# A change to a kernel

A Trainium2 kernel in raw Bass. Each change is traced through the code before it is run; then its result is given, and at the end why.

## The inputs

The reference program's inputs, by name, type and shape:

~~~text
x: float32 [128, 64, 128]
ctx_1024: float32 [128, 64, 128]
itok_BxS_0_4095: int32 [128, 64]
itok_BxS_0_511: int32 [128, 64]
L0_xattn_Wq: float32 [128, 128]
L0_xattn_bq: float32 [128]
L0_xattn_Wk: float32 [128, 128]
L0_xattn_bk: float32 [128]
L0_xattn_Wv: float32 [128, 128]
L0_xattn_bv: float32 [128]
L0_xattn_Wo: float32 [128, 128]
L0_xattn_bo: float32 [128]
L0_ffn_w1: float32 [512, 128]
L0_ffn_b1: float32 [512]
L0_ffn_w2: float32 [128, 512]
L0_ffn_b2: float32 [128]
L1_xattn_Wq: float32 [128, 128]
L1_xattn_bq: float32 [128]
L1_xattn_Wk: float32 [128, 128]
L1_xattn_bk: float32 [128]
L1_xattn_Wv: float32 [128, 128]
L1_xattn_bv: float32 [128]
L1_xattn_Wo: float32 [128, 128]
L1_xattn_bo: float32 [128]
L1_ffn_sim_matrix: float32 [128, 16]
L1_ffn_gates: float32 [16]
L1_ffn_q_proj: float32 [16, 128, 128]
L1_ffn_k_proj: float32 [16, 128, 128]
L1_ffn_v_proj: float32 [16, 128, 128]
L1_ffn_o_proj: float32 [16, 128, 128]
L2_xattn_Wq: float32 [128, 128]
L2_xattn_Wkv: float32 [16, 128]
L2_xattn_Wc: float32 [128, 128]
L2_ffn_attn_nw: float32 [128]
L2_ffn_attn_nb: float32 [128]
L2_ffn_wg: float32 [128, 8]
L2_ffn_inter_w: float32 [8, 128, 512]
L2_ffn_inter_b: float32 [8, 512]
L2_ffn_output_w: float32 [8, 512, 128]
L2_ffn_output_b: float32 [8, 128]
L2_ffn_res_inter_w: float32 [128, 512]
L2_ffn_res_inter_b: float32 [512]
L2_ffn_res_output_w: float32 [512, 128]
L2_ffn_res_output_b: float32 [128]
L2_ffn_res_coef: float32 [128, 2]
L3_xattn_kv_pos_ids: int32 [64]
L3_xattn_Wq: float32 [128, 128]
L3_xattn_Wkv: float32 [128, 256]
L3_xattn_Wo: float32 [128, 128]
L3_ffn_W_in: float32 [128, 512]
L3_ffn_b_in: float32 [512]
L3_ffn_W_out: float32 [512, 128]
L3_ffn_b_out: float32 [128]
~~~

## The kernel

This version passes the check below. Parts that the changes do not touch are left out, as marked.

~~~python
from contextlib import ExitStack
from collections import namedtuple
import concourse.bass as bass
import numpy as np
from concourse import mybir
ALU = mybir.AluOpType
ACT = mybir.ActivationFunctionType
AX_X = mybir.AxisListType.X
F32 = mybir.dt.float32
BF16 = mybir.dt.bfloat16
I32 = mybir.dt.int32
P = 128
D = 128
S = 64
H = 16
HD = D // H
TG = 4
GT = TG * P
SG = GT // S
LANES = 2
INV = 5
# ... lines 22 to 35 left out
    def did(self, ins):
        ins.then_inc(self.sem, 1)
        self.n += 1
        return self.n
    def wait(self, n=None):
        n = self.n if n is None else n
        self.eng.wait_ge(self.sem, n if self.i is None else self.per * self.i + n)
    def close(self):
        assert self.i is None or self.per == self.n, f"a round has {self.n} steps, not {self.per}"
def wait(eng, sem, value):
    if not isinstance(value, int) or value > 0:
        eng.wait_ge(sem, value)
def settle(eng, k):
    eng.sem_inc(k.settled, 1)
def pipeline(eng, count, parts, unroll=2, behind=2):
# ... lines 51 to 71 left out
def sems(nc, ctx, phase, names):
    s = namedtuple("Semaphores", names)(*(nc.alloc_semaphore(f"{phase}_{n}") for n in names.split()))
    def give_back():
        nc.clear_and_free_semaphores(list(s))
        nc.all_engine_barrier()
    ctx.callback(give_back)
    return s
# ... lines 79 to 89 left out
        last = dve.tensor_scalar(h[:, j, :], k.x[:, t, :], k.mv[:, t, 0:1], k.rstd[:, bass.ds(t, 1)],
                                 ALU.subtract, ALU.mult)
# ... lines 92 to 103 left out
        last = dve.bn_aggr(k.mvn[:, u, j, :], k.bn6[:, u, j, :])
# ... lines 105 to 116 left out
def x_update_dve(dve, k, s, g, par, y, tiles=TG):
    wait(dve, s.x_done, g - 1)
    wait(dve, s.xb_ready, g + 1)
    y(k.xn[:, par, 0:tiles])
    dve.wait_ge(s.xn_ready, g + 1)
    stats_of_xn(dve, k, s, g, par, tiles)
def stats_of_xn(dve, k, s, g, par, tiles):
    chain = Chain(dve, s.stats_chain, g, tiles)
# ... lines 125 to 129 left out
        last = dve.bn_aggr(k.mvn[:, par, j, :], k.bn6[:, par, j, :])
    last.then_inc(s.stats_ready, 1)
def xb_pool(pool, k, s, g, par, row=None, tiles=TG):
    wait(pool, s.xn_ready, g - 1)
    settle(pool, k)
    x = k.x[:, bass.ds(tiles * g, tiles), :]
    if row is None:
        pool.tensor_copy(k.xb[:, par, 0:tiles], x).then_inc(s.xb_ready, 1)
    else:
        pool.tensor_tensor(k.xb[:, par, 0:tiles], x, row[:, :].unsqueeze(1).to_broadcast([P, tiles, D]),
                           ALU.add).then_inc(s.xb_ready, 1)
def x_copy_pool(pool, k, s, g, par, tiles=TG):
    pool.wait_ge(s.xn_ready, g + 1)
    settle(pool, k)
    pool.tensor_copy(k.x[:, bass.ds(tiles * g, tiles), :], k.xn[:, par, 0:tiles])
    pool.wait_ge(s.stats_ready, g + 1)
    settle(pool, k)
    pool.tensor_copy(k.mv[:, bass.ds(tiles * g, tiles), :], k.mvn[:, par, 0:tiles]).then_inc(s.x_done, 1)
def four_transposes(pe, k, out, src):
    for j in range(TG):
        last = pe.transpose(out[:, P * j:P * j + P], src[:, j, :], k.ident[:, :])
    return last
def phase_start(nc, k):
    with ExitStack() as ctx:
# ... lines 154 to 157 left out
        bn6 = ctx.enter_context(nc.sbuf_tensor("start_bn6", [P, k.NT, 6], F32))
# ... lines 159 to 186 left out
def phase_l0_attention(nc, k):
    d = k.dram
    with ExitStack() as ctx:
        def sb(name, shape, dt=F32):
            return ctx.enter_context(nc.sbuf_tensor(f"l0a_{name}", shape, dt))
# ... lines 192 to 195 left out
        bv = sb("bv", [P, 1])
# ... lines 197 to 207 left out
        oT = sb("oT", [P, LANES, GT])
        ps = k.psum
# ... lines 210 to 343 left out
def quantise_rows(dve, chain, q, h, scal, mean):
    amax, r, inv, rec = scal[:, 0, :], scal[:, 1, :], scal[:, INV, :], scal[:, 6, :]
# ... lines 346 to 355 left out
def phase_l0_ffn(nc, k):
    d = k.dram
    FC = F0 // P
    with ExitStack() as ctx:
        def sb(name, shape, dt=F32):
            return ctx.enter_context(nc.sbuf_tensor(f"l0f_{name}", shape, dt))
# ... lines 362 to 380 left out
        half = sb("half", [P, TG])
        ps = k.psum
# ... lines 383 to 424 left out
        def _(act):
# ... lines 426 to 441 left out
            def copy_q2T(g, par):
                act.wait_ge(s.q2T_psum, g + 1)
                wait(act, s.y_psum, g - 1)
# ... lines 445 to 449 left out
        def _(pool):
            pool.wait_ge(s.weights, 16 * 4)
            pool.memset(half[:, :], -0.5).then_inc(s.half_ready, 1)
            pool.wait_ge(s.half_ready, 1)
            def rms2(g, par):
# ... lines 455 to 459 left out
                pool.tensor_tensor(scal[:, par, 4, :], scal[:, par, 3, :], half[:, :], ALU.pow).then_inc(s.rms2_ready, 1)
# ... lines 461 to 463 left out
        def _(dve):
# ... lines 465 to 467 left out
            chain.wait(chain.did(dve.tensor_tensor(rms[:, :], rms[:, :], k.mv[:, :, 1], ALU.mult)))
            dve.tensor_scalar(rms[:, :], rms[:, :], 1e-5, None, ALU.add).then_inc(s.rms_var, 1)
            dve.wait_ge(s.weights, 16 * 4)
            for n, (w, wq, count) in enumerate(((w1f[:, :], w1[:, :], F0 * D), (w2f[:, :], w2[:, :, :].rearrange("p c n -> p (c n)"), F0 * D))):
                dve.tensor_reduce(wsum[:, n:n + 1], w, AX_X, ALU.add, apply_absolute_value=True).then_inc(s.w_part, 1)
# ... lines 473 to 475 left out
                chain.wait(chain.did(dve.reciprocal(inverse, mean)))
                chain.wait(chain.did(dve.tensor_scalar(w, w, inverse, ROUND, ALU.mult, ALU.add)))
                chain.wait(chain.did(dve.tensor_scalar(w, w, ROUND, 1.0, ALU.subtract, ALU.min)))
                dve.tensor_scalar(wq, w, -1.0, None, ALU.max).then_inc(s.w_ready, 1)
            dve.wait_ge(s.rms_std, 1)
            dve.reciprocal(rms[:, :], rms[:, :]).then_inc(s.rms_ready, 1)
            dve.wait_ge(s.rms_ready, 1)
            def quantise_x(g, par):
                chain = Chain(dve, s.a_chain, g, TG + 12)
                wait(dve, s.q_ready, g)
# ... lines 486 to 492 left out
                chain.wait(chain.did(dve.tensor_reduce(scal1[:, par, 0, :], h[:, :, :], AX_X, ALU.max, apply_absolute_value=True)))
                wait(dve, s.qT_psum, g - 1)
                quantise_rows(dve, chain, q[:, par], h[:, :, :], scal1[:, par], wsum[:, 2:3]).then_inc(s.q_ready, 1)
                chain.close()
            def bias(g, par):
# ... lines 498 to 512 left out
                chain.close()
            def new_x(g, par):
                dve.wait_ge(s.y_psum, g + 1)
                def scaled(xn):
                    for j in range(TG):
                        last = dve.scalar_tensor_tensor(out=xn[:, j, :], in0=ps[7][:, D * j:D * j + D], scalar=scal[:, par, INV, j:j + 1],
                                                        in1=k.xb[:, par, j, :], op0=ALU.mult, op1=ALU.add)
# ... lines 520 to 569 stand in the diff
                    settle(pool, k)
                    pool.tensor_copy(
                        vbd[64 * p:64 * p + 64, par].rearrange("p b (a e) (f n) -> p (b a) (e f) n", e=2, f=2)[:, :, 0:4:3, HD * p:HD * p + HD],
# ... lines 573 to 691 stand in the diff
        def sb(name, shape, dt=F32):
            return ctx.enter_context(nc.sbuf_tensor(f"l1p_{name}", shape, dt))
# ... lines 694 to 699 stand in the diff
        ps = k.psum
        block = ctx.enter_context(nc.Block())
        @block.sync
        def _(sp):
            for n, name in enumerate("qkv"):
# ... lines 705 to 710 stand in the diff
                for copy in range(2):
                    sp.dma_start(ctx2[:, par, :, copy, :], k.dram["ctxT"][:, bass.ds(g * GT, GT)].rearrange("c (q n) -> c q n", n=S))\
                        .then_inc(s.ctx_loaded, 16)
# ... lines 714 to 720 stand in the diff
                four_transposes(pe, k, ps[par], h[:, par]).then_inc(s.hT_psum, 1)
            def keys(g, par):
                pe.wait_ge(s.ctx_loaded, 32 * (g + 1))
                wait(pe, s.k_ready, g - 1)
                pe.matmul(ps[4 + par][:, :], w[:, 1, :], ctx2[:, par, :, 0, :], start=True, stop=True).then_inc(s.k_psum, 1)
                wait(pe, s.v_ready, g)
                for q in range(SG):
                    last = pe.matmul(ps[6 + q // 4][:, D * (q % 4):D * (q % 4) + D], ctx2[:, par, q], w[:, 2, :],
                                     start=True, stop=True)
                last.then_inc(s.v_psum, 1)
            def queries(g, par):
                pe.wait_ge(s.hT_ready, g + 1)
                wait(pe, s.q_ready, g - 1)
                pe.matmul(ps[2 + par][:, :], w[:, 0, :], hT[:, par, :], start=True, stop=True).then_inc(s.q_psum, 1)
            pipeline(pe, k.NG, [(0, turn), (0, keys), (1, queries)])
# ... lines 736 to 742 stand in the diff
                act.copy(hT[:, par, :], ps[par]).then_inc(s.hT_ready, 1)
            def store_k(g, par):
                act.wait_ge(s.k_psum, g + 1)
                settle(act, k)
                act.activation(r.kT[:, bass.ds(GT * g, GT)], ps[4 + par], ACT.Identity, bias=bqk[:, 1:2]).then_inc(s.k_ready, 1)
            def store_q(g, par):
                act.wait_ge(s.q_psum, g + 1)
                settle(act, k)
                act.activation(r.qT[:, bass.ds(GT * g, GT)], ps[2 + par], ACT.Identity, bias=bqk[:, 0:1]).then_inc(s.q_ready, 1)
            pipeline(act, k.NG, [(0, copy_hT), (0, store_k), (1, store_q)])
# ... lines 753 to 771 stand in the diff
    chain.wait(chain.did(dve.tensor_tensor(w.hot, z, w.top.unsqueeze(2).to_broadcast(shape), ALU.is_equal)))
    chain.wait(chain.did(dve.tensor_tensor(w.hot, w.hot, count.unsqueeze(1).to_broadcast(shape), ALU.mult)))
    chain.wait(chain.did(dve.tensor_reduce(w.index, w.hot, AX_X, ALU.min)))
    chain.wait(chain.did(dve.tensor_tensor(w.hot, count.unsqueeze(1).to_broadcast(shape),
                                           w.index.unsqueeze(2).to_broadcast(shape), ALU.is_equal)))
def phase_l1_ffn(nc, k):
    E = 16
    PARTS = 3
    with ExitStack() as ctx:
        def sb(name, shape, dt=F32):
            return ctx.enter_context(nc.sbuf_tensor(f"l1f_{name}", shape, dt))
        s = sems(nc, ctx, "l1f", X_SEMS + "weights w_chain sim_sums sim_root sigmoid norm_var norm_std h_ready hT_psum hT_ready "
# ... lines 784 to 803 left out
        prob = sb("prob", [P, TG, P])
        c1 = sb("c1", [P, 3, TG])
        pT = sb("pT", [P, TG, P])
        aoT = sb("aoT", [P, 2, GT])
        yT = sb("yT", [P, TG, P])
        ps = k.psum
        psb0 = ps[0].bitcast(BF16)
        block = ctx.enter_context(nc.Block())
        first_top, first_index, count_top, rec, second_top = range(5)
        @block.sync
        def _(sp):
            for n, name in enumerate("qkvo"):
                sp.dma_start(w[:, n], k.dram[f"L1_ffn_{name}_proj"]).then_inc(s.weights, 16)
            sp.dma_start(sim[:, 0, :], k.dram["L1_ffn_sim_matrix"]).then_inc(s.weights, 16)
            sp.dma_start(gates[:, :], k.dram["L1_ffn_gates"]).then_inc(s.weights, 16)
            sp.dma_start(self32[:, :, :].rearrange("p e n -> p (e n)"), k.dram["selector"]).then_inc(s.weights, 16)
# ... lines 820 to 824 left out
        def _(pe):
# ... lines 826 to 828 left out
            def turn(g, m):
                pe.wait_ge(s.h_ready, g + 1)
                wait(pe, s.xn_ready, g - 3)
                wait(pe, s.rwT_ready, g)
                four_transposes(pe, k, ps[0], h).then_inc(s.hT_psum, 1)
# ... lines 834 to 863 left out
            def score(g, m):
                pe.wait_ge(s.q_copied, g + 1)
                wait(pe, s.ao_ready, g)
                pe.matmul(ps[1], k.identb[:, :], k.causal2b[:, :], start=True, stop=False, skip_group_check=True)
                for j in range(TG):
                    last = pe.matmul(ps[1][:, P * j:P * j + P], qT[:, P * j:P * j + P], kT[:, P * j:P * j + P],
                                     start=False, stop=True, skip_group_check=True)
                last.then_inc(s.score_psum, 1)
# ... lines 872 to 874 left out
            def weigh(g, m):
                pe.wait_ge(s.pT_ready, g + 1)
                pe.wait_ge(s.v_copied, g + 1)
                for j in range(TG):
                    last = pe.matmul(ps[1][:, P * j:P * j + P], v[:, m % 2, j, :], pT[:, j, :], start=True, stop=True)
                last.then_inc(s.ao_psum, 1)
# ... lines 881 to 899 left out
        def _(act):
# ... lines 901 to 923 left out
            def exp(g, m):
                act.wait_ge(s.c_ready, g + 1)
                act.activation(prob[:, :, :], prob[:, :, :], ACT.Exp, scale=float(D) ** -0.5).then_inc(s.exp_ready, 1)
            def copy_pT(g, m):
                act.wait_ge(s.pT_psum, g + 1)
                act.copy(pT[:, :, :].rearrange("p t n -> p (t n)"), ps[1]).then_inc(s.pT_ready, 1)
# ... lines 930 to 940 left out
        def _(dve):
# ... lines 942 to 1015 left out
            def centre(g, m):
                dve.wait_ge(s.score_psum, g + 1)
                sc = ps[1].rearrange("p (t n) -> p t n", n=P)
                dve.tensor_reduce(c1[:, 0, :], sc, AX_X, ALU.max).then_inc(s.c_chain, 1)
                dve.wait_ge(s.c_chain, 3 * g + 1)
                dve.tensor_tensor(prob[:, :, :], sc, c1[:, 0, :].unsqueeze(2).to_broadcast([P, TG, P]), ALU.subtract)\
                    .then_inc(s.c_ready, 1)
            def normalise(g, m):
                dve.wait_ge(s.exp_ready, g + 1)
                dve.tensor_reduce(c1[:, 1, :], prob[:, :, :], AX_X, ALU.add).then_inc(s.c_chain, 1)
                dve.wait_ge(s.c_chain, 3 * g + 2)
                dve.reciprocal(c1[:, 2, :], c1[:, 1, :]).then_inc(s.c_chain, 1)
                dve.wait_ge(s.c_chain, 3 * g + 3)
                dve.tensor_tensor(prob[:, :, :], prob[:, :, :], c1[:, 2, :].unsqueeze(2).to_broadcast([P, TG, P]), ALU.mult)\
                    .then_inc(s.p_ready, 1)
# ... lines 1031 to 1035 left out
            def new_x(g, m):
                dve.wait_ge(s.yt_psum, g + 1)
                def add(xn):
                    dve.tensor_tensor(xn, k.xb[:, m % 2], ps[0].rearrange("p (t c) -> p t c", c=D), ALU.add).then_inc(s.xn_ready, 1)
                x_update_dve(dve, k, s, g, m % 2, add)
            pipeline(dve, k.NG, [(0, norm), (2, centre), (0, first_gate), (1, weigh_x), (2, normalise), (3, weigh_ao), (3, new_x)], unroll=4)
def l2_projections(nc, k, r):
    with ExitStack() as ctx:
        def sb(name, shape, dt=F32):
            return ctx.enter_context(nc.sbuf_tensor(f"l2p_{name}", shape, dt))
# ... lines 1046 to 1055 left out
        top = sb("top", [P, 2, TG])
        hotT = sb("hotT", [P, SG, 2, S])
        ps = k.psum
# ... lines 1059 to 1069 left out
        def _(pe):
            pe.wait_ge(s.weights, 16 * 2)
            def turn(g, m):
                pe.wait_ge(s.h_ready, g + 1)
                wait(pe, s.hT_ready, g)
                four_transposes(pe, k, ps[0], h).then_inc(s.hT_psum, 1)
# ... lines 1076 to 1095 left out
            def score(g, m):
# ... lines 1097 to 1104 left out
            def project(g, m):
                wait(pe, s.kvw_ready, g)
                for j in range(TG):
                    last = pe.matmul(ps[4 + j // 2][:, 2 * D * (j % 2):2 * D * (j % 2) + 2 * D], ctxT[:, m, P * j:P * j + P], wkv[:, :],
                                     start=True, stop=True)
                last.then_inc(s.kvw_psum, 1)
# ... lines 1111 to 1171 left out
def l3_projections(nc, k, r):
    NP = k.NT + 1
    with ExitStack() as ctx:
        def sb(name, shape, dt=F32):
            return ctx.enter_context(nc.sbuf_tensor(f"l3p_{name}", shape, dt))
# ... lines 1177 to 1194 left out
        ps = k.psum
# ... lines 1196 to 1209 left out
        def _(pe):
            pe.wait_ge(s.weights, 16 * 5)
            def turn(g, m):
                pe.wait_ge(s.h_ready, g + 1)
                wait(pe, s.hT_ready, g)
                wait(pe, s.q_stored, g - 2)
                four_transposes(pe, k, ps[0], h).then_inc(s.hT_psum, 1)
# ... lines 1217 to 1221 left out
            def project(g, m):
# ... lines 1223 to 1243 left out
        def _(act):
# ... lines 1245 to 1252 left out
            def store_k(g, m):
                act.wait_ge(s.kT_psum, g + 1)
                settle(act, k)
                act.copy(r.kT[:, bass.ds(GT * g, GT)], ps[1]).then_inc(s.k_stored, 1)
            def store_q(g, m):
                act.wait_ge(s.qT_psum, g + 1)
                settle(act, k)
                act.copy(r.qT[:, bass.ds(GT * g, GT)], ps[0]).then_inc(s.q_stored, 1)
            pipeline(act, k.NG, [(0, copy_hT), (2, store_k), (2, store_q)])
        @block.vector
        def _(dve):
# ... lines 1264 to 1317 left out
            def store_v(g, m):
                dve.wait_ge(s.v_psum, g + 1)
                store_v2(dve, k, r, g).then_inc(s.v_stored, 1)
            pipeline(dve, k.NG, [(0, norm), (1, rope_k), (1, rope_q), (1, store_v)])
def l3_masks(nc, k, r, masks):
    with ExitStack() as ctx:
        s = sems(nc, ctx, "l3m", "chain")
# ... lines 1325 to 1328 left out
        def _(dve):
            chain = Chain(dve, s.chain)
            chain.wait(chain.did(dve.tensor_tensor(away[:, :, :], k.count64.unsqueeze(1).to_broadcast([P, k.NT, S]),
                                                   r.segments[:, :].unsqueeze(2).to_broadcast([P, k.NT, S]), ALU.subtract)))
            chain.wait(chain.did(dve.tensor_scalar(far[:, :, :], away[:, :, :], float(-LOOKBACK), NEG, ALU.is_lt, ALU.mult)))
            chain.wait(chain.did(dve.tensor_scalar(away[:, :, :], away[:, :, :], 0.0, NEG, ALU.is_gt, ALU.mult)))
            chain.wait(chain.did(dve.tensor_tensor(masks[:, :, :], away[:, :, :], far[:, :, :], ALU.add)))
def phase_l3_attention(nc, k):
    with ExitStack() as ctx:
        r = residents(nc, k, ctx, "l3", segments=True)
        l3_projections(nc, k, r)
        masks = ctx.enter_context(nc.sbuf_tensor("l3_masks", [P, k.NT, S], BF16))
        mask_b = ctx.enter_context(nc.sbuf_tensor("l3_mask", [P, 2, S], BF16))
# ... lines 1342 to 1348 stand in the diff
            pe.wait_ge(ready, t + 1)
            return mask_b[:, par].unsqueeze(1).to_broadcast([P, 4, S])
        attention_core(nc, k, "l3a", r, float(HD) ** -0.5, "L3_xattn_Wo", Mask(rhs=rhs, copy=copy))
W_MOST = 127.0
A_MOST = 32767.0
def phase_l3_ffn(nc, k):
    FC = F0 // P
    with ExitStack() as ctx:
        def sb(name, shape, dt=F32):
            return ctx.enter_context(nc.sbuf_tensor(f"l3f_{name}", shape, dt))
# ... lines 1359 to 1368 left out
def activation_scale(dve, chain, w, n):
    chain.wait(chain.did(dve.tensor_scalar(w.inv[:, n:n + 1], w.inv[:, n:n + 1], 1e-8, None, ALU.max)))
    chain.wait(chain.did(dve.reciprocal(w.most[:, n:n + 1], w.inv[:, n:n + 1])))
    chain.did(dve.tensor_scalar(w.most[:, n:n + 1], w.most[:, n:n + 1], A_MOST, None, ALU.mult))
    chain.wait(chain.did(dve.tensor_scalar(w.inv[:, n:n + 1], w.inv[:, n:n + 1], 1.0 / A_MOST, None, ALU.mult)))
def l3_ffn_scales(nc, k, w):
    FC = F0 // P
    with ExitStack() as ctx:
        s = sems(nc, ctx, "l3s", "var_ready std_ready rstd_ready weights w_chain win_ready win_psum h_chain most_ready all_ready")
        h = ctx.enter_context(nc.sbuf_tensor("l3s_h", [P, 2, TG, D], F32))
        top = ctx.enter_context(nc.sbuf_tensor("l3s_top", [P, 2], F32))
        block = ctx.enter_context(nc.Block())
        @block.sync
        def _(sp):
            for dst, name in ((w.in_T, "L3_ffn_W_inT"), (w.wout, "L3_ffn_W_out")):
                sp.dma_start(dst[:, :, :].rearrange("p a b -> p (a b)"), k.dram[name]).then_inc(s.weights, 16)
            for dst, name in ((w.b_in, "L3_ffn_b_in"), (w.b_out, "L3_ffn_b_out")):
                sp.dma_start(dst[:, :], k.dram[name]).then_inc(s.weights, 16)
# ... lines 1387 to 1401 left out
        def _(dve):
# ... lines 1403 to 1423 left out
            def largest(g, m):
# ... lines 1425 to 1428 left out
                chain.wait(chain.did(dve.tensor_reduce(top[:, m:m + 1], h[:, m].rearrange("p t c -> p (t c)"), AX_X, ALU.max,
# ... lines 1430 to 1435 left out
def l3_ffn_up(nc, k, w):
    FC = F0 // P
    with ExitStack() as ctx:
        def sb(name, shape, dt=F32):
            return ctx.enter_context(nc.sbuf_tensor(f"l3u_{name}", shape, dt))
# ... lines 1441 to 1444 left out
        top = sb("top", [P, 2])
        ps = k.psum
        block = ctx.enter_context(nc.Block())
        @block.tensor
        def _(pe):
            def turn(g, m):
                pe.wait_ge(s.h_ready, g + 1)
                wait(pe, s.split_ready, g - 1)
                four_transposes(pe, k, ps[m], h[:, m]).then_inc(s.hT_psum, 1)
# ... lines 1454 to 1462 left out
        def _(act):
# ... lines 1464 to 1468 left out
            def gelu(g, m):
                act.wait_ge(s.f_psum, g + 1)
                settle(act, k)
                for c in range(FC):
                    last = act.activation(w.hidden[:, c, bass.ds(GT * g, GT)], ps[4 + c], ACT.Gelu,
                                          bias=w.b_in[:, c:c + 1], scale=w.scale[:, 0, c:c + 1])
# ... lines 1475 to 1507 left out
def l3_ffn_down(nc, k, w):
    FC = F0 // P
    with ExitStack() as ctx:
        def sb(name, shape, dt=F32):
            return ctx.enter_context(nc.sbuf_tensor(f"l3d_{name}", shape, dt))
        s = sems(nc, ctx, "l3d", "scale_chain f_chain f_ready y_psum xb_ready xn_ready stored")
        f = sb("f", [P, 2, FC, GT])
        ps = k.psum
# ... lines 1516 to 1538 left out
        def _(dve):
# ... lines 1540 to 1548 left out
            def new_x(g, m):
                dve.wait_ge(s.y_psum, g + 1)
                dve.wait_ge(s.xb_ready, g + 1)
                wait(dve, s.stored, 16 * (g - 1))
                dve.scalar_tensor_tensor(out=k.xn[:, m], in0=ps[m].rearrange("p (t c) -> p t c", c=D), scalar=w.inv[:, 1:2],
                                         in1=k.xb[:, m], op0=ALU.mult, op1=ALU.add).then_inc(s.xn_ready, 1)
            pipeline(dve, k.NG, [(0, quantise), (1, new_x)])
EXPERTS = 8
def phase_l2_ffn(nc, k):
    FC = F0 // P
    with ExitStack() as ctx:
        def sb(name, shape, dt=F32):
            return ctx.enter_context(nc.sbuf_tensor(f"l2f_{name}", shape, dt))
        cap = max(4, -(-k.NT * P // EXPERTS))
        w = namedtuple("L2Ffn", "cap slots rows hot gate coef slot back nw nb sent answers")(
            cap=cap, slots=EXPERTS * cap,
            rows=sb("rows", [P, k.NT, D]),
# ... lines 1566 to 1574 left out
def l2_ffn_gate(nc, k, w):
    FC = F0 // P
    N = EXPERTS + 2
    with ExitStack() as ctx:
        def sb(name, shape, dt=F32):
            return ctx.enter_context(nc.sbuf_tensor(f"l2g_{name}", shape, dt))
# ... lines 1581 to 1588 left out
        both = sb("both", [P, k.NT])
# ... lines 1590 to 1598 left out
        ps = k.psum
# ... lines 1600 to 1630 left out
        def _(pe):
            pe.wait_ge(s.weights, 16 * 7)
            def turn(g, m):
                pe.wait_ge(s.h_ready, g + 1)
                wait(pe, s.aT_ready, g)
                four_transposes(pe, k, ps[0], h[:, m]).then_inc(s.aT_psum, 1)
# ... lines 1637 to 1656 left out
        def _(act):
# ... lines 1658 to 1665 left out
            def exp(g, m):
                act.wait_ge(s.shift_ready, g + 1)
                act.activation(gates[:, m].rearrange("p a b -> p (a b)"), gates[:, m].rearrange("p a b -> p (a b)"), ACT.Exp)\
                    .then_inc(s.gate_exp, 1)
# ... lines 1670 to 1677 left out
        def _(dve):
# ... lines 1679 to 1724 left out
            def new_x(g, m):
# ... lines 1726 to 1734 left out
                def add(xn):
                    dve.tensor_tensor(xn, y[:, :, :], k.xb[:, m], ALU.add).then_inc(s.xn_ready, 1)
# ... lines 1737 to 1739 left out
def l2_ffn_send(nc, k, w):
    NT = k.NT
    with ExitStack() as ctx:
        def sb(name, shape, dt=F32):
            return ctx.enter_context(nc.sbuf_tensor(f"l2s_{name}", shape, dt))
# ... lines 1745 to 1750 left out
        ps = k.psum
# ... lines 1752 to 1799 left out
def l2_ffn_experts(nc, k, w):
    FC = F0 // P
    C = min(GT, w.cap)
    CT = C // P
    per = w.cap // C
    with ExitStack() as ctx:
        def sb(name, shape, dt=F32):
            return ctx.enter_context(nc.sbuf_tensor(f"l2e_{name}", shape, dt))
# ... lines 1808 to 1814 left out
        rows = sb("rows", [P, 2, CT, D])
# ... lines 1816 to 1818 left out
        ps = k.psum
# ... lines 1820 to 1832 left out
        def _(pe):
            def turn(n, m):
                pe.wait_ge(s.rows_loaded, 16 * (n + 1))
                wait(pe, s.rT_ready, n)
                for j in range(CT):
                    last = pe.transpose(ps[0][:, P * j:P * j + P], rows[:, m % 2, j, :], k.ident)
                last.then_inc(s.rT_psum, 1)
# ... lines 1840 to 1846 left out
            def down(n, m):
# ... lines 1848 to 1853 left out
                last.then_inc(s.y_psum, 1)
            pipeline(pe, items, [(0, turn), (2, down), (1, up)], unroll=2 * per)
        @block.scalar
        def _(act):
            def scale(n, m):
                act.wait_ge(s.rT_psum, n + 1)
                wait(act, s.f_psum, n - 1)
                act.activation(rT[:, m % 2, :], ps[0][:, 0:C], ACT.Identity, bias=w.nb[:, 0:1], scale=w.nw[:, 0:1]).then_inc(s.rT_ready, 1)
            def gelu(n, m):
                act.wait_ge(s.f_psum, n + 1)
                wait(act, s.y_psum, n)
# ... lines 1865 to 1869 left out
        def _(dve):
            def bias(n, m):
                dve.wait_ge(s.y_psum, n + 1)
                wait(dve, s.stored, 16 * (n - 1))
                dve.tensor_tensor(y[:, m % 2], ps[2 + m % 2][:, 0:CT * D].rearrange("p (t c) -> p t c", c=D),
                                  b2[:, expert(m), :].unsqueeze(1).to_broadcast([P, CT, D]), ALU.add).then_inc(s.y_ready, 1)
# ... lines 1876 to 1891 left out
def l2_ffn_gather(nc, k, w):
    with ExitStack() as ctx:
        s = sems(nc, ctx, "l2h", X_SEMS + "gathered scaled")
# ... lines 1895 to 1902 left out
        def _(dve):
            dve.wait_ge(s.gathered, 16 * k.NT)
            def new_x(g, m):
                wait(dve, s.x_done, g - 1)
# ... lines 1907 to 1910 left out
                last.then_inc(s.xn_ready, 1)
                dve.wait_ge(s.xn_ready, g + 1)
                stats_of_xn(dve, k, s, g, m, TG)
            pipeline(dve, k.NG, [(0, new_x)])
def constant_parts():
    p = np.arange(P)
    n = np.arange(P)
    return {
        "ident": np.eye(P),
        "ones": np.ones((P, P)),
        "frequency": np.broadcast_to((np.float32(1.0) / np.float32(10000.0) ** (np.arange(0, HD, 2, dtype=np.float32) / np.float32(HD))).astype(np.float32), (P, HALF)),
        "count64": np.broadcast_to(np.arange(64.0), (P, 64)),
        "count8": np.broadcast_to(np.arange(8.0) - 8, (P, 8)),
        "before": p[:, None] < n[None, :],
        "token": p[:, None] + P * np.arange(TILES_MAX)[None, :],
        "count16": np.broadcast_to(np.arange(16.0) - 16, (P, 16)),
        "count128": np.broadcast_to(np.arange(128.0) - 128, (P, 128)),
        "same2": np.where(n[None, :] // S == p[:, None] // S, 0.0, NEG),
        "causal2": np.where((n[None, :] % P // S == p[:, None] // S) & (n[None, :] % S <= p[:, None] % S), 0.0, NEG),
# ... lines 1930 to 1935 stand in the diff
def constant_columns():
    at, columns = 0, {}
    for name, a in constant_parts().items():
        columns[name] = (at, at + a.shape[1])
        at += a.shape[1]
    return columns
def build_program(nc, dram, tokens):
    NT = tokens // P
    with ExitStack() as ctx:
        k = Core()
        k.dram, k.NT, k.NG = dram, NT, NT // TG
        k.x = ctx.enter_context(nc.sbuf_tensor("x", [P, NT, D], F32))
        k.mv = ctx.enter_context(nc.sbuf_tensor("mean_var", [P, NT, 2], F32))
        k.rstd = ctx.enter_context(nc.sbuf_tensor("rstd", [P, NT], F32))
        k.xn = ctx.enter_context(nc.sbuf_tensor("xn", [P, LANES, TG, D], F32))
        k.xb = ctx.enter_context(nc.sbuf_tensor("xb", [P, LANES, TG, D], F32))
        k.mvn = ctx.enter_context(nc.sbuf_tensor("mvn", [P, LANES, TG, 2], F32))
# ... lines 1953 to 1955 left out
        k.pad = ctx.enter_context(nc.sbuf_tensor("pad", [P, 1], F32))
        k.bn6 = ctx.enter_context(nc.sbuf_tensor("bn6", [P, LANES, TG, 6], F32))
        k.consts = ctx.enter_context(nc.sbuf_tensor("consts", [P, dram["consts"].shape[1]], F32))
        k.identb = ctx.enter_context(nc.sbuf_tensor("identb", [P, P], BF16))
# ... lines 1960 to 1963 left out
        def constant(name):
            lo, hi = columns[name]
            return k.consts[:, lo:hi]
        k.ident = constant("ident")
        k.ones = constant("ones")
        k.frequency = constant("frequency")
        k.count64 = constant("count64")
        k.count8 = constant("count8")
        k.before = constant("before")
        k.token = constant("token")
        k.count16 = constant("count16")
        k.count128 = constant("count128")
        k.same2 = constant("same2")
        k.causal2 = constant("causal2")
# ... lines 1978 to 1983 stand in the diff
        phase_l0_attention(nc, k)
        phase_l0_ffn(nc, k)
        phase_l1_attention(nc, k)
        phase_l1_ffn(nc, k)
        phase_l2_attention(nc, k)
        phase_l2_ffn(nc, k)
        phase_l3_attention(nc, k)
        phase_l3_ffn(nc, k)
def kernel(**inputs):
    import numpy as _np
# ... lines 1994 to 1999 left out
    lay = {"x": a["x"].reshape(tokens, D), "ctxT": a["ctx_1024"].reshape(tokens, D).T, "consts": constants()}
    for n in ("L0_xattn_Wq", "L0_xattn_Wk", "L0_xattn_Wv", "L0_xattn_Wo"):
        lay[n] = a[n]
    def rows(v):
        return _np.broadcast_to(v[None, :], (P, v.shape[0]))
# ... lines 2005 to 2015 left out
    lay["positions"] = _np.concatenate([pos, _np.tile(a["L3_xattn_kv_pos_ids"], 2)[:, None]], axis=1)
# ... lines 2017 to 2027 left out
    lay["L2_ffn_attn_nb"] = a["L2_ffn_attn_nb"][:, None]
    lay["L2_ffn_expert_sets"] = _np.concatenate([
# ... lines 2030 to 2032 left out
        _np.broadcast_to(a["L2_ffn_output_b"][:, None, :], (8, P, D))], axis=2).reshape(8 * P, -1)
    lay["L2_xattn_WqT"] = a["L2_xattn_Wq"].T
    lay["L2_xattn_WcT"] = a["L2_xattn_Wc"].T
    kv = a["L2_xattn_Wkv"].T
    lay["L2_xattn_WkvT_heads"] = _np.concatenate([_np.tile(kv[:, :HD], H), _np.tile(kv[:, HD:], H)], axis=1)
    lay["L1_ffn_sim_matrix"] = a["L1_ffn_sim_matrix"]
    lay["L1_ffn_gates"] = rows(a["L1_ffn_gates"])
# ... lines 2040 to 2051 stand in the diff
    lay["L0_ffn_b1"] = rows(a["L0_ffn_b1"])
    lay["L0_ffn_b2"] = rows(a["L0_ffn_b2"])
    for n in ("L0_xattn_bq", "L0_xattn_bk", "L0_xattn_bo"):
        lay[n + "_x4"] = _np.tile(a[n], TG)[None, :]
    lay["L0_xattn_bv"] = a["L0_xattn_bv"][:, None]
    arrays, aps = {}, {}
    for n, v in lay.items():
        v = _np.ascontiguousarray(v)
# ... lines 2060 to 2065 left out
~~~

## The check

Each version is built for the chip and then run in the instruction-level simulator with its race detector on. The run must end, and the outputs must be finite and agree with the reference within bounds. A version can fail by a data race, a semaphore race, a deadlock, NaN or inf, wrong values, a read of memory that it has not written, or a refusal by the build. The simulator fills memory that was never written with NaN and refuses most reads of bytes that still belong to an earlier tile.

## Change 1, to the kernel above

~~~diff
--- before.py
+++ after.py
@@ -520,50 +520,50 @@
                     last.then_inc(s.xn_ready, 1)
                 x_update_dve(dve, k, s, g, par, scaled)
             pipeline(dve, k.NG, [(0, quantise_x), (1, bias), (2, quantise_h), (3, new_x)])
-def attention_core(nc, k, name, r, softmax_scale, wo_name, mask=None, bv=None, bo=None):
+def attention_core(nc, k, name, r, softmax_scale, wo_name, mask=None, bo=None):
+    assert k.NT % TG == 0
     with ExitStack() as ctx:
         def sb(n, shape, dt=F32):
             return ctx.enter_context(nc.sbuf_tensor(f"{name}_{n}", shape, dt))
-        s = sems(nc, ctx, name, "xb_ready xn_ready stats_chain stats_ready x_done weights cleared q_ready v_ready score_psum max_ready "
-                 "centred exp_ready sum_ready rec16_ready rec_ready pT_psum pT_ready o_psum recT_ready o_scaled o_ready y_psum")
+        s = sems(nc, ctx, name, "biased xn_ready stats_chain stats_ready mv_copied weights cleared q_ready v_ready score_psum max_ready "
+                 "centred exp_ready pT_psum pT_ready o_psum rec_ready o_ready y_psum")
         wo = sb("wo", [P, D])
-        bias_v = sb("bias_v", [P, 1])
         orow = sb("orow", [P, D])
         kbd = sb("kbd", [P, 2, 2, 4, S])
         qT = sb("qT", [P, 2, P])
         vbd = sb("vbd", [P, 2, 2, H // 2, 32])
-        top = sb("top", [P, 2, 16])
+        top = sb("top", [P, 16])
         prob = sb("prob", [P, 2, 16, S])
         pT = sb("pT", [P, 2, 8, P])
-        total = sb("total", [P, 2, H])
-        rec16 = sb("rec16", [P, 2, H])
-        rec = sb("rec", [P, 2, D])
-        recT = sb("recT", [P, P])
+        rec = sb("rec", [P, P])
         oT = sb("oT", [P, 2, P])
         ps = k.psum
         block = ctx.enter_context(nc.Block())
-        scores = k.banks[:, 0:4, 0:4 * S].rearrange("p a (b n) -> p a b n", n=S)
-        oT_psum, recT_psum = ps[6][:, 0:P], ps[6][:, P:2 * P]
+        scores = [k.banks[:, 0:4, 4 * S * u:4 * S * u + 4 * S].rearrange("p a (b n) -> p a b n", n=S) for u in range(2)]
+        oT_psum = [ps[6][:, 2 * P * u:2 * P * u + P] for u in range(2)]
+        sum_psum = [ps[6][:, 2 * P * u + P:2 * P * u + 2 * P] for u in range(2)]
+        y_psum = ps[7].rearrange("p (t c) -> p t c", c=D)
         @block.sync
         def _(sp):
             sp.dma_start(wo[:, :], k.dram[wo_name]).then_inc(s.weights, 16)
-            sp.dma_start(bias_v[:, :], k.dram[bv or "zero_column"]).then_inc(s.weights, 16)
             sp.dma_start(orow[:, :], k.dram[bo or "zero_row"]).then_inc(s.weights, 16)
         @block.gpsimd
         def _(pool):
-            pool.wait_ge(s.weights, 16 * 3)
+            pool.wait_ge(s.weights, 16 * 2)
             pool.memset(vbd[:, :, :, :, :].rearrange("p a b c d -> p (a b c d)"), 0.0).then_inc(s.cleared, 1)
             pool.wait_ge(s.cleared, 1)
-            def prepare(t, par):
+            def prepare(t, j):
+                par = j % 2
                 if mask and mask.copy:
                     mask.copy(pool, t, par, s.score_psum)
-                wait(pool, s.score_psum, 2 * (t - 1))
+                wait(pool, s.score_psum, t - 1)
                 settle(pool, k)
                 pool.tensor_tensor(kbd[:, par],
                                    r.kT[:, bass.ds(P * t, P)].rearrange("p (b n) -> p b n", b=2).unsqueeze(2).to_broadcast([P, 2, 4, S]),
                                    k.headmask.unsqueeze(1).unsqueeze(3).to_broadcast([P, 2, 4, S]), ALU.mult)
                 pool.tensor_copy(qT[:, par], r.qT[:, bass.ds(P * t, P)]).then_inc(s.q_ready, 1)
-            def prepare_v(t, par):
+            def prepare_v(t, j):
+                par = j % 2
                 wait(pool, s.o_psum, t - 1)
                 wait(pool, s.q_ready, upto(t + 3, k.NT))
                 for p in range(2):
@@ -573,119 +573,132 @@
                         r.v2[64 * p:64 * p + 64, bass.ds(2 * t, 2), :].rearrange("p b (a e n) -> p (b a) e n", e=2, n=HD)
                     ).then_inc(s.v_ready, 1)
                     pool.wait_ge(s.v_ready, 2 * t + 1 + p)
-            pipeline(pool, k.NT, [(5, lambda t, par: x_copy_pool(pool, k, s, t, par, 1)),
-                                  (3, lambda t, par: xb_pool(pool, k, s, t, par, orow, 1)),
-                                  (0, prepare), (2, prepare_v)])
+            def add_bias(t, j):
+                if bo and j == TG - 1:
+                    settle(pool, k)
+                    x = k.x[:, bass.ds(t - TG + 1, TG), :]
+                    pool.tensor_tensor(x, x, orow[:, :].unsqueeze(1).to_broadcast([P, TG, D]), ALU.add).then_inc(s.biased, TG)
+            def copy_mv(t, j):
+                if j == TG - 1:
+                    pool.wait_ge(s.stats_ready, t + 1)
+                    settle(pool, k)
+                    pool.tensor_copy(k.mv[:, bass.ds(t - TG + 1, TG), :], k.mvn[:, 0]).then_inc(s.mv_copied, TG)
+            pipeline(pool, k.NT, [(5, copy_mv), (2, add_bias), (0, prepare), (2, prepare_v)], unroll=TG)
         @block.tensor
         def _(pe):
-            pe.wait_ge(s.weights, 16 * 3)
-            def score(t, par):
+            pe.wait_ge(s.weights, 16 * 2)
+            def score(t, j):
+                par = j % 2
                 pe.wait_ge(s.q_ready, t + 1)
+                wait(pe, s.centred, t - 1)
+                if mask:
+                    rhs = mask.rhs(pe, t, par)
+                    for a in range(4):
+                        pe.matmul(scores[par][:, a], k.identb[:, :], rhs, start=True, stop=False, skip_group_check=True)
                 for a in range(4):
                     lo = 32 * a
-                    if a % 2 == 0:
-                        wait(pe, s.centred, 2 * t - 1 + a // 2)
-                    if mask:
-                        pe.matmul(scores[:, a], k.identb[:, :], mask.rhs(pe, t, par), start=True, stop=False,
-                                  skip_group_check=True)
                     for b in range(2):
-                        last = pe.matmul(scores[S * b:S * b + S, a].rearrange("p h n -> p (h n)"),
+                        last = pe.matmul(scores[par][S * b:S * b + S, a].rearrange("p h n -> p (h n)"),
                                          qT[lo:lo + 32, par, S * b:S * b + S],
                                          kbd[lo:lo + 32, par, b].rearrange("p h n -> p (h n)"), start=not mask, stop=True,
                                          skip_group_check=True)
-                    if a % 2:
-                        last.then_inc(s.score_psum, 1)
-            def turn(t, par):
+                last.then_inc(s.score_psum, 1)
+            def turn(t, j):
+                par = j % 2
                 pe.wait_ge(s.exp_ready, t + 1)
                 wait(pe, s.pT_ready, t)
                 for n in range(8):
                     last = pe.transpose(ps[4 + n // 4][:, P * (n % 4):P * (n % 4) + P],
                                         prob[:, par, 2 * n:2 * n + 2, :], k.ident[:, :])
                 last.then_inc(s.pT_psum, 1)
-            def weigh(t, par):
+            def weigh(t, j):
+                par = j % 2
                 pe.wait_ge(s.pT_ready, t + 1)
                 pe.wait_ge(s.v_ready, 2 * t + 2)
-                wait(pe, s.o_scaled, t)
+                wait(pe, s.o_ready, t - 1)
+                for a in range(4):
+                    for e in range(2):
+                        pe.matmul(sum_psum[par][32 * a:32 * a + 32, :], k.pairsum[:, 32 * e:32 * e + 32], pT[:, par, 2 * a + e, :],
+                                  start=(e == 0), stop=(e == 1), skip_group_check=True)
                 for b in range(2):
                     for a in range(4):
-                        for j in range(2):
-                            pe.matmul(oT_psum[32 * a:32 * a + 32, S * b:S * b + S], vbd[:, par, b, 2 * a + j, :],
-                                      pT[:, par, 2 * a + j, S * b:S * b + S], start=(j == 0), stop=(j == 1), skip_group_check=True)
-                pe.wait_ge(s.rec_ready, t + 1)
-                pe.transpose(recT_psum, rec[:, par], k.ident[:, :]).then_inc(s.o_psum, 1)
-            def project(t, par):
+                        for e in range(2):
+                            last = pe.matmul(oT_psum[par][32 * a:32 * a + 32, S * b:S * b + S], vbd[:, par, b, 2 * a + e, :],
+                                             pT[:, par, 2 * a + e, S * b:S * b + S], start=(e == 0), stop=(e == 1),
+                                             skip_group_check=True)
+                last.then_inc(s.o_psum, 1)
+            def project(t, j):
                 pe.wait_ge(s.o_ready, t + 1)
-                wait(pe, s.xn_ready, t)
-                pe.matmul(ps[7][:, 0:D], oT[:, par], wo[:, :], start=True, stop=True)\
-                    .then_inc(s.y_psum, 1)
-            pipeline(pe, k.NT, [(1, score), (2, turn), (4, project), (3, weigh)])
+                if j == 0:
+                    wait(pe, s.xn_ready, t)
+                pe.matmul(y_psum[:, j, :], oT[:, j % 2], wo[:, :], start=True, stop=True).then_inc(s.y_psum, 1)
+            pipeline(pe, k.NT, [(1, score), (2, turn), (4, project), (3, weigh)], unroll=TG)
         @block.scalar
         def _(act):
-            def copy_pT(t, par):
+            def copy_pT(t, j):
                 act.wait_ge(s.pT_psum, t + 1)
                 wait(act, s.o_psum, t - 1)
-                act.copy(pT[:, par].rearrange("p a n -> p (a n)"), k.banks[:, 4:6, :].rearrange("p a n -> p (a n)")).then_inc(s.pT_ready, 1)
-            def exp(t, par):
-                act.wait_ge(s.centred, 2 * t + 2)
-                all_heads = prob[:, par].rearrange("p a n -> p (a n)")
+                act.copy(pT[:, j % 2].rearrange("p a n -> p (a n)"), k.banks[:, 4:6, :].rearrange("p a n -> p (a n)")).then_inc(s.pT_ready, 1)
+            def exp(t, j):
+                act.wait_ge(s.centred, t + 1)
+                all_heads = prob[:, j % 2].rearrange("p a n -> p (a n)")
                 act.activation(all_heads, all_heads, ACT.Exp, scale=softmax_scale).then_inc(s.exp_ready, 1)
-            pipeline(act, k.NT, [(2, copy_pT), (1, exp)])
+            pipeline(act, k.NT, [(2, copy_pT), (1, exp)], unroll=TG)
         @block.vector
         def _(dve):
-            dve.wait_ge(s.weights, 16 * 3)
-            def centre(t, par):
-                wait(dve, s.centred, 2 * (t - 1))
-                for i in range(2):
-                    banks, heads = slice(2 * i, 2 * i + 2), slice(8 * i, 8 * i + 8)
-                    dve.wait_ge(s.score_psum, 2 * t + 1 + i)
-                    dve.tensor_reduce(top[:, par, heads], scores[:, banks], AX_X, ALU.max).then_inc(s.max_ready, 1)
-                    dve.wait_ge(s.max_ready, 2 * t + 1 + i)
-                    if i == 0:
-                        wait(dve, s.pT_psum, t - 1)
-                        wait(dve, s.sum_ready, t - 1)
-                    dve.tensor_tensor(prob[:, par, heads].rearrange("p (a b) n -> p a b n", a=2), scores[:, banks],
-                                      top[:, par, heads].rearrange("p (a b) -> p a b", a=2).unsqueeze(3).to_broadcast([P, 2, 4, S]),
-                                      ALU.subtract).then_inc(s.centred, 1)
-            def reciprocals(t, par):
-                dve.wait_ge(s.exp_ready, t + 1)
-                wait(dve, s.rec16_ready, t - 1)
-                dve.tensor_reduce(total[:, par], prob[:, par], AX_X, ALU.add).then_inc(s.sum_ready, 1)
-                dve.wait_ge(s.sum_ready, t + 1)
-                wait(dve, s.rec_ready, t - 1)
-                dve.reciprocal(rec16[:, par], total[:, par]).then_inc(s.rec16_ready, 1)
-                dve.wait_ge(s.rec16_ready, t + 1)
-                wait(dve, s.o_psum, t - 1)
-                dve.tensor_copy(rec[:, par].rearrange("p (h e) -> p h e", e=HD),
-                                rec16[:, par].unsqueeze(2).to_broadcast([P, H, HD])).then_inc(s.rec_ready, 1)
-            def normalise(t, par):
+            dve.wait_ge(s.weights, 16 * 2)
+            def centre(t, j):
+                par = j % 2
+                dve.wait_ge(s.score_psum, t + 1)
+                dve.tensor_reduce(top[:, :].rearrange("p (a b) -> p a b", a=4), scores[par], AX_X, ALU.max).then_inc(s.max_ready, 1)
+                dve.wait_ge(s.max_ready, t + 1)
+                wait(dve, s.pT_psum, t - 1)
+                dve.tensor_tensor(prob[:, par].rearrange("p (a b) n -> p a b n", a=4), scores[par],
+                                  top[:, :].rearrange("p (a b) -> p a b", a=4).unsqueeze(3).to_broadcast([P, 4, 4, S]),
+                                  ALU.subtract).then_inc(s.centred, 1)
+            def normalise(t, j):
+                par = j % 2
                 dve.wait_ge(s.o_psum, t + 1)
+                dve.reciprocal(rec[:, :], sum_psum[par]).then_inc(s.rec_ready, 1)
+                dve.wait_ge(s.rec_ready, t + 1)
                 wait(dve, s.y_psum, t - 1)
-                wait(dve, s.o_scaled, t)
-                dve.tensor_copy(recT[:, :], recT_psum).then_inc(s.recT_ready, 1)
-                dve.wait_ge(s.recT_ready, t + 1)
-                dve.tensor_tensor(oT[:, par], oT_psum, recT[:, :], ALU.mult).then_inc(s.o_scaled, 1)
-                dve.wait_ge(s.o_scaled, t + 1)
-                dve.tensor_scalar(oT[:, par], oT[:, par], bias_v[:, 0:1], None, ALU.add).then_inc(s.o_ready, 1)
-            def new_x(t, par):
+                dve.tensor_tensor(oT[:, par], oT_psum[par], rec[:, :], ALU.mult).then_inc(s.o_ready, 1)
+            def new_x(t, j):
+                if j < TG - 1:
+                    return
+                tile = t - TG + 1
+                x = k.x[:, bass.ds(tile, TG), :]
+                chain = Chain(dve, s.stats_chain, tile, 1)
                 dve.wait_ge(s.y_psum, t + 1)
-                def add(xn):
-                    dve.tensor_tensor(xn[:, 0], k.xb[:, par, 0], ps[7][:, 0:D], ALU.add)\
-                        .then_inc(s.xn_ready, 1)
-                x_update_dve(dve, k, s, t, par, add, 1)
-            parts = [(2, reciprocals), (1, centre), (4, new_x), (3, normalise)]
-            pipeline(dve, k.NT, parts)
+                if bo:
+                    dve.wait_ge(s.biased, t + 1)
+                dve.tensor_tensor(x, x, y_psum, ALU.add).then_inc(s.xn_ready, TG)
+                dve.wait_ge(s.xn_ready, t + 1)
+                for n in range(TG):
+                    chain.did(dve.bn_stats(k.bn6[:, 0, n, :], k.x[:, bass.ds(tile + n, 1), :]))
+                chain.wait()
+                wait(dve, s.mv_copied, tile)
+                dve.memset(k.pad[:, :], 0.0)
+                for n in range(TG):
+                    last = dve.bn_aggr(k.mvn[:, 0, n, :], k.bn6[:, 0, n, :])
+                last.then_inc(s.stats_ready, TG)
+            pipeline(dve, k.NT, [(1, centre), (3, normalise), (4, new_x)], unroll=TG)
 def residents(nc, k, ctx, name, segments=None):
     return Residents(
         qT=ctx.enter_context(nc.sbuf_tensor(f"{name}_qT", [P, k.NT * P], F32)),
         kT=ctx.enter_context(nc.sbuf_tensor(f"{name}_kT", [P, k.NT * P], F32)),
         v2=ctx.enter_context(nc.sbuf_tensor(f"{name}_v2", [P, 2 * k.NT, D // 2], F32)),
         segments=segments and ctx.enter_context(nc.sbuf_tensor(f"{name}_segments", [P, k.NT], F32)))
-def store_v2(dve, k, r, g):
+def store_v2(dve, k, r, g, row=None):
     for p in range(2):
         half = slice(64 * p, 64 * p + 64)
-        last = dve.tensor_scalar(r.v2[half, bass.ds(SG * g, SG), :].rearrange("k q (j n) -> k (q j) n", n=HD),
-                                 k.banks[half, 6:8, :].rearrange("k b (j n) -> k (b j) n", n=2 * HD)[:, :, HD * p:HD * p + HD],
-                                 0.0, None, ALU.add)
+        out = r.v2[half, bass.ds(SG * g, SG), :].rearrange("k q (j n) -> k q j n", n=HD)
+        psum = k.banks[half, 6:8, :].rearrange("k b (q j n) -> k (b q) j n", j=HD, n=2 * HD)[:, :, :, HD * p:HD * p + HD]
+        if row is None:
+            last = dve.tensor_scalar(out, psum, 0.0, None, ALU.add)
+        else:
+            bias = row[half, :].rearrange("k (j n) -> k j n", n=2 * HD)[:, :, HD * p:HD * p + HD]
+            last = dve.tensor_tensor(out, psum, bias.unsqueeze(1).to_broadcast([64, SG, HD, HD]), ALU.add)
     return last
 def l1_projections(nc, k, r):
     with ExitStack() as ctx:
@@ -694,6 +707,7 @@
         s = sems(nc, ctx, "l1p", "var_ready std_ready rstd_ready weights ctx_loaded h_ready hT_psum hT_ready k_psum k_ready v_psum v_ready q_psum q_ready")
         w = sb("w", [P, 3, D])
         bqk = sb("bqk", [P, 2])
+        bv = sb("bv", [P, D])
         ctx2 = sb("ctx2", [P, 2, SG, 2, S])
         h = sb("h", [P, 2, TG, D])
         hT = sb("hT", [P, 2, GT])
@@ -705,6 +719,7 @@
                 sp.dma_start(w[:, n, :], k.dram[f"L1_xattn_W{name}T"]).then_inc(s.weights, 16)
             for n, name in enumerate("qk"):
                 sp.dma_start(bqk[:, n:n + 1], k.dram[f"L1_xattn_b{name}"]).then_inc(s.weights, 16)
+            sp.dma_start(bv[:, :], k.dram["L1_xattn_bv"]).then_inc(s.weights, 16)
             def load(g, par):
                 wait(sp, s.v_psum, g - 1)
                 wait(sp, s.ctx_loaded, 32 * g)
@@ -714,7 +729,7 @@
             pipeline(sp, k.NG, [(0, load)])
         @block.tensor
         def _(pe):
-            pe.wait_ge(s.weights, 16 * 5)
+            pe.wait_ge(s.weights, 16 * 6)
             def turn(g, par):
                 pe.wait_ge(s.h_ready, g + 1)
                 wait(pe, s.hT_ready, g - 1)
@@ -736,7 +751,7 @@
         @block.scalar
         def _(act):
             finish_stats_act(act, k, s)
-            act.wait_ge(s.weights, 16 * 5)
+            act.wait_ge(s.weights, 16 * 6)
             def copy_hT(g, par):
                 act.wait_ge(s.hT_psum, g + 1)
                 wait(act, s.q_psum, g - 1)
@@ -753,19 +768,20 @@
         @block.vector
         def _(dve):
             finish_stats_dve(dve, k, s)
+            dve.wait_ge(s.weights, 16 * 6)
             def norm(g, par):
                 wait(dve, s.hT_psum, g - 1)
                 layernorm(dve, k, h[:, par], g).then_inc(s.h_ready, 1)
             def store_v(g, par):
                 dve.wait_ge(s.v_psum, g + 1)
-                store_v2(dve, k, r, g).then_inc(s.v_ready, 1)
+                store_v2(dve, k, r, g, bv).then_inc(s.v_ready, 1)
             pipeline(dve, k.NG, [(0, norm), (0, store_v)])
 def phase_l1_attention(nc, k):
     with ExitStack() as ctx:
         r = residents(nc, k, ctx, "l1")
         l1_projections(nc, k, r)
         mask = Mask(rhs=lambda pe, t, par: k.causalb[:, :])
-        attention_core(nc, k, "l1a", r, float(HD) ** -0.5, "L1_xattn_WoT", mask, "L1_xattn_bv", "L1_xattn_bo")
+        attention_core(nc, k, "l1a", r, float(HD) ** -0.5, "L1_xattn_WoT", mask, "L1_xattn_bo")
 def first_max(dve, chain, z, count, w):
     shape = [P, z.shape[1], z.shape[2]]
     chain.wait(chain.did(dve.tensor_reduce(w.top, z, AX_X, ALU.max)))
@@ -1342,7 +1358,7 @@
         l3_masks(nc, k, r, masks)
         ready = ctx.enter_context(nc.semaphore("l3_mask_ready"))
         def copy(pool, t, par, used):
-            wait(pool, used, 2 * (t - 1))
+            wait(pool, used, t - 1)
             settle(pool, k)
             pool.tensor_copy(mask_b[:, par], masks[:, bass.ds(t, 1), :]).then_inc(ready, 1)
         def rhs(pe, t, par):
@@ -1930,6 +1946,7 @@
         "headmask": (p[:, None] % 32) // HD == np.arange(4)[None, :],
         "causal": np.where(np.arange(4 * S)[None, :] % S > p[:, None] % S, NEG, 0.0),
         "headblock": p[:, None] // HD == n[None, :] // HD,
+        "pairsum": n[None, :64] % 32 // HD == 2 * (n[None, :64] // 32) + p[:, None] // S,
     }
 def constants():
     return np.concatenate([np.asarray(a, np.float32) for a in constant_parts().values()], axis=1)
@@ -1978,6 +1995,7 @@
         k.headmask = constant("headmask")
         k.causal = constant("causal")
         k.headblock = constant("headblock")
+        k.pairsum = constant("pairsum")
         k.banks = ctx.enter_context(nc.psum_tensor("banks", [P, 8, BANK], F32))
         k.psum = [k.banks[:, b, :] for b in range(8)]
         phase_start(nc, k)
@@ -2040,12 +2058,11 @@
     q = _np.arange(P)[:, None, None]
     lay["selector"] = ((q % 32 == _np.arange(16)[None, :, None]) & (q < 96) & _np.ones((1, 1, P), bool)).astype(_np.float32).reshape(P, 16 * P)
     lay["zero_row"] = _np.zeros((P, D), _np.float32)
-    lay["zero_column"] = _np.zeros((P, 1), _np.float32)
     for n in "qkvo":
         lay[f"L1_xattn_W{n}T"] = a[f"L1_xattn_W{n}"].T
     for n in "qk":
         lay[f"L1_xattn_b{n}"] = a[f"L1_xattn_b{n}"][:, None]
-    lay["L1_xattn_bv"] = a["L1_xattn_bv"][:, None]
+    lay["L1_xattn_bv"] = rows(a["L1_xattn_bv"])
     lay["L1_xattn_bo"] = rows(a["L1_xattn_bo"])
     lay["L0_ffn_w1T"] = a["L0_ffn_w1"].T
     lay["L0_ffn_w2T"] = a["L0_ffn_w2"].T.reshape(F0 // P, P, D).transpose(1, 0, 2).reshape(P, F0)
~~~

### Trace

1. Inventory, in diff order.
- `attention_core` signature: `bv` goes, and an assert on `k.NT % TG` comes.
- Semaphores: `xb_ready`, `x_done`, `sum_ready`, `rec16_ready`, `recT_ready`, `o_scaled` go; `biased` and `mv_copied` come.
- SBUF: `top` shrinks from two lanes to `[P, 16]`, `rec` becomes `[P, P]`, and `bias_v`, `total`, `rec16`, `recT` go.
- PSUM: `scores[u]` is columns 256u to 256u+255 of banks 0-3. `oT_psum[u]` and `sum_psum[u]` all lie in bank 6. `y_psum` is all of bank 7.
- Pool: `add_bias` and `copy_mv` work once per four tiles, on `k.x`, `k.mv`, `k.mvn[:, 0]`.
- PE: one `score_psum` count per tile, row sums by matmul with `k.pairsum`, four projections per bank.
- ACT: counts follow `centred`.
- DVE: one reduce and one subtract per tile, `normalise` from `sum_psum`, in-place `new_x` for four tiles.
- `store_v2` takes a bias row; `l1_projections` loads `bv` and waits for 96.
- Mask copy count, `pairsum` constant, host layouts.

2. Row sums. `pT[p, 2a+e, n]` holds head 4a + 2e + p//64. Output row 32a+m belongs to head 4a + m//8. The constant at column 32e+m is one when m//8 == 2e + p//64, which matches. For a=1, e=1, p=70: head 7, m in 24..31. Four values of `a` fill all 128 rows. The centred maximum contributes exp(0)=1, so `reciprocal` meets nothing near zero.

3. Do the start flags in bank 6 destroy a sum? For quadrant a, e=0 starts and e=1 adds directly after it. The later `oT` starts clear bits, not data, as the Trainium skill's PSUM page states, and each of those pairs is adjacent as well. The mask matmuls start all four banks before the adds, and the b=0 and b=1 adds use different quadrants. In bank 7 each projection is a single complete matmul. The values hold.

4. `store_v2`. PSUM reads as `[64, 8, 8, 8]`: 2 banks × 4 groups, then j, then 8 of 16 columns. The bias is `[64, 8, 8]` broadcast over the eight groups, with the same column choice. One input is PSUM and the other SBUF, both starting at the same partition. A softmax row sums to one, so adding the bias to v equals the old addition after weighing. The DMA increments number 3+2+1=6, and `dve.wait_ge(s.weights, 16 * 6)` covers the new read.

5. Could the grouped counts deadlock? `new_x` at t=3 waits `y_psum`≥4 and, with `bo`, `biased`≥4; `add_bias(3)` runs in pool round 5 and adds 4. It leaves `xn_ready`=4, and `project(4)` waits for 4. The `stats_chain` waits are 4, then 4+4=8, against four increments per group. `copy_mv(3)` waits `stats_ready`≥4 in round 8, while `new_x(3)` needs only earlier prepares. `prepare_v(t)` wants `q_ready` up to t+3, met by the `prepare(t+2)` before it. No cycle appears. The body of `pipeline` is left out; its lags are taken as rounds and `j` as t mod 4.

6. Bank 7. `project(4)` waits `xn_ready`≥4, so it follows the DVE read of group 0, and within a group only PE touches the bank. Ordered.

7. Bank 6. `weigh(t)` waits only `o_ready` t-1, which is `normalise(t-2)`. Could it write while `normalise(t-1)` reads the other half? PE places `project(t-1)` before `weigh(t)` in the round, and that waits `o_ready`≥t, thus `normalise(t-1)` complete. The hazard is shut by `pe.wait_ge(s.o_ready, t + 1)` in `project`. The same wait also protects the single `rec` buffer.

8. Banks 0-3. `score(t)` waits `wait(pe, s.centred, t - 1)`, so only `centre(t-2)` is finished. Take t=5, par 1: it needs `centred`≥4, that is `centre(3)`. `centre(4)` begins once `score_psum`≥5 and reads `scores[0]`, columns 0-255 of banks 0-3, on all partitions. `score(5)` writes columns 256-511 of those same banks and partitions. Does another PE wait order them? Between `score(4)` and `score(5)` PE runs `turn(3)`, which needs `exp(3)`; `project(1)`, which needs `normalise(1)`; and `weigh(2)`, which needs `pT_ready` 3. DVE runs `centre(4)` before `normalise(2)`, so `project(1)` depends on the previous DVE round only. `exp(4)` is first demanded by `turn(4)`, after `score(5)`. `q_ready`≥6 comes from a pool gated by `score_psum`≥4, not by `centre(4)`.

9. Hence `score(5)` on PE and both reads of `centre(4)` on DVE have no order, in one bank and quadrant. The bytes are disjoint, yet the PSUM page counts a PE write beside a VectorE read as a collision even at disjoint columns. The old code guarded by bank: `wait(pe, s.centred, 2 * t - 1 + a // 2)` let PE into banks 0-1 only after their reader had finished, and into 2-3 likewise. The new split of columns lacks that protection, for masked and unmasked layers alike.

10. `top`, now one lane. `centre(t)` reduces into `top` while the subtract of `centre(t-1)` may be its last reader. The removed `wait(dve, s.centred, 2 * (t - 1))` had covered the old two-lane reuse. Nothing DVE waits on before `centre(5)` implies `centred`≥5: `score_psum`≥6 follows from `centred`≥4. The queue is FIFO and the Trainium skill describes a drain between DVE operations, but calls that drain no visibility fence for a read after write. Of this write after read it does not say. This is a second, weaker suspicion.

11. Remaining reuse. `bn6[:, 0]` and `mvn[:, 0]`: `copy_mv(3)` waits for the statistics before `prepare(8)` in the pool's order, and tile 8 feeds `centre(8)`, which precedes `new_x(7)`. Both are thereby ordered. `prob[par]` waits `pT_psum` t-1. `mask_b[par]` waits `score_psum` t-1, hence `score(t-2)`. `kbd` and `qT` likewise. `k.x` slices of pool and DVE meet only through `biased`.

12. Weighing. Arithmetic, counts and operands hold. The leading fault is the unordered PE write and DVE read in banks 0-3 from step 8, reachable from the first overlapping tiles; the `top` reuse ranks below and would be the same class. The forecast is a data race by PSUM bank conflict, with the reservation that a detector comparing only bytes could let it through.

Verdict before the run: it fails with a data race (chance of passing: 27 in 100).

### Result

The version failed with a data race.

~~~text
PsumBankConflict: PSUM bank conflict (core 0): DVE READ(banks) and the earlier PE WRITE(banks) both use PSUM bank 0, partitions 0-31, and nothing orders them: the earlier instruction is PE instruction #1519 and engine DVE is only synchronized with PE instructions through #1518.
Prior Instruction I-3461 :  PE Matmult wait:S[l1a_q_ready]>=2 out=[dt.float32@banks_set+256:[[4096, 128], [1, 256]]] in=[dt.bfloat16@causalb_set:[[256, 128], [1, 256]], dt.bfloat16@identb_set:[[128, 128], [1, 128]]] start_tensor_calc=True stop_tensor_calc=False tile_size=(128, 128) tile_position=(0, 0) 
Current Instruction I-4188 : DVE TensorReduce wait:S[l1a_score_psum]>=1 out=[dt.float32@l1a_top_set:[[16, 128], [1, 16]]] in=[dt.float32@banks_set:[[4096, 128], [512, 4], [64, 4], [1, 64]]] op=AluOpType.max axis=AxisListType.X  update:S[l1a_max_ready]++1
~~~

## Trying a fix

Steps 8 and 9 found this. PE #1519, at `banks_set+256` and gated by `l1a_q_ready` 2, is the first mask matmul of `score(1)`; the DVE reduce waiting for `l1a_score_psum` 1 is `centre(0)`, synchronised only through #1518. `score(t)` needs `centred` at `t`.

~~~diff
--- before.py
+++ after.py
@@ -591,5 +591,5 @@
                 par = j % 2
                 pe.wait_ge(s.q_ready, t + 1)
-                wait(pe, s.centred, t - 1)
+                wait(pe, s.centred, t)
                 if mask:
                     rhs = mask.rhs(pe, t, par)
~~~

`score(t)` now follows the subtract of `centre(t-1)`, the last reader of banks 0-3; the same path through `score_psum` orders the reuse of `top`. No cycle arises: `centre(t-1)` needs `score(t-1)` and `turn(t-3)`, both earlier on PE, and the normalisations before it need only earlier `weigh` and `project` calls. Banks 6 and 7 look ordered. Left-out layers or a wrong value could still hide a second fault, but a pass is more likely. Chance of passing: 82 in 100.

The patched version passed the check.

The run confirms that `wait(pe, s.centred, t)` removes the reported conflict and that no second fault shows in this check; the patched version was not run on a chip. The wait cures the fault: every reader of banks 0-3 in `centre(t-1)` finishes before `score(t)` writes. It gives up the overlap of those two, so the column halves of `scores` no longer let PE run ahead.

## Why change 1 failed

The rule is per bank and quadrant: the Trainium skill's page "PSUM — Partial Sum Buffer" states it for a TensorE write beside a VectorE read, disjoint columns included. Before the change, `wait(pe, s.centred, 2 * t - 1 + a // 2)` held each pair of banks until its reader was done.

A chip would be harmed when the accesses overlap: the page reports `PSUM_COLLISION` and wrong data for the reader. This kernel on a chip: not run.

The trace in hindsight. Steps 8 and 9 decided it. The message shows the pair four tiles earlier than the example t=5. One claim in step 10 is false: that nothing DVE waits on before `centre(5)` implies `centred` >= 5. In the round order the trace assumes, `normalise(2)` stands between `centre(4)` and `centre(5)`, and its `dve.wait_ge(s.rec_ready, t + 1)` waits for a `reciprocal` queued behind the subtract of `centre(4)` in the FIFO queue. The suspicion about `top` remains only for the first tiles, such as `centre(1)` after `centre(0)`, where no `normalise` stands between them. The result settles the closing reservation of step 12: the checker compares banks, not only bytes.

That suspicion is neither confirmed nor cleared by the failing run. The patched version lacks it: `score_psum` >= t+1 there implies `centred` >= t, so the last reader of `top` is done. Steps 5, 7, 8 and 11 rested on the left-out body of `pipeline` for round order and for `j`. The argument of the try that no cycle arises rested on the same left-out round order.

To carry over. When a change double-buffers a PSUM tensor by columns, check whether both halves share a bank and quadrant; if they do, the accesses of two engines to the two halves must still be ordered, whichever goes first.
